# A change to a kernel

A Trainium2 kernel in Tile for eight cores. Each change is traced through the code before it is run; then its result is given, and at the end why.

## The inputs

From the reference program:

~~~python
kernel_name = 'mk_adj_ffn_d1_adj_r2_20ecc3'
~~~

The reference program's inputs, by name, type and shape, before any split over the cores:

~~~text
x: bfloat16 [128, 128, 128]
adj: bfloat16 [128, 128, 128]
L0_gnn_e_weight: bfloat16 [128, 128]
L0_gnn_Wx: bfloat16 [128, 128]
L0_gnn_Wh: bfloat16 [128, 128]
L0_gnn_b: bfloat16 [128]
L0_ffn_gate_w: bfloat16 [128, 16]
L0_ffn_gate_b: bfloat16 [16]
L0_ffn_w1: bfloat16 [16, 128, 256]
L0_ffn_b1: bfloat16 [16, 256]
L0_ffn_w2: bfloat16 [16, 256, 128]
L0_ffn_b2: bfloat16 [16, 128]
L0_ffn_gamma: bfloat16 [128]
L0_ffn_beta: bfloat16 [128]
~~~

## The kernel

This version passes the check below.

~~~python
import contextlib
from concourse import mybir, masks
import concourse.bass as bass
BF = mybir.dt.bfloat16
F32 = mybir.dt.float32
ALU = mybir.AluOpType
ACTF = mybir.ActivationFunctionType
ENG = mybir.EngineType
NB = 16
L = 128
D = 128
NE = 16
S = 8
NCH = L // S
SP_ = 32
NA = 10
NXP = 6
def input_shard_spec():
    cores = ("core_a", "core_b", "hbm")
    return {"x": (cores, None, None), "adj": (cores, None, None)}
def kernel(tc, ins, outs):
    nc = tc.nc
    x, adj = ins["x"], ins["adj"]
    out = outs[0]
    st = contextlib.ExitStack()
    with st:
        cst = st.enter_context(tc.tile_pool(name="cst", bufs=1))
        wk = st.enter_context(tc.tile_pool(name="wk", bufs=3))
        big = st.enter_context(tc.tile_pool(name="big", bufs=3))
        hp = st.enter_context(tc.tile_pool(name="hp", bufs=5))
        dr = st.enter_context(tc.tile_pool(name="dr", bufs=3, space=bass.MemoryType.DRAM))
        ppx = st.enter_context(tc.tile_pool(name="ppx", bufs=2, space=bass.MemoryType.PSUM))
        ppz = st.enter_context(tc.tile_pool(name="ppz", bufs=3, space=bass.MemoryType.PSUM))
        ppo = st.enter_context(tc.tile_pool(name="ppo", bufs=1, space=bass.MemoryType.PSUM))
        ppt = st.enter_context(tc.tile_pool(name="ppt", bufs=2, space=bass.MemoryType.PSUM))
        x_l = cst.tile([128, NB, D], BF, name="x_l")
        g_l = cst.tile([128, NB, L], BF, name="g_l")
        ew = cst.tile([128, 128], BF, name="ew")
        wx = cst.tile([128, 128], BF, name="wx")
        wh = cst.tile([128, 128], BF, name="wh")
        bvec = cst.tile([128, 1], BF, name="bvec")
        gw = cst.tile([128, NE], BF, name="gw")
        b2 = cst.tile([128, D], BF, name="b2")
        gam = cst.tile([128, D], BF, name="gam")
        bet = cst.tile([128, D], BF, name="bet")
        gbt = cst.tile([128, NE], BF, name="gbt")
        w1 = cst.tile([128, NE, 256], BF, name="w1")
        x_t = cst.tile([128, NCH, D], BF, name="x_t")
        w2 = cst.tile([128, NE, 2, D], BF, name="w2")
        for q in range(4):
            bs = slice(q * 4, q * 4 + 4)
            nc.sync.dma_start(out=x_l[:, bs, :], in_=x[bs].rearrange("b l d -> l b d"))
            nc.sync.dma_start(out=g_l[:, bs, :], in_=adj[bs].rearrange("b l d -> l b d"))
        nc.scalar.dma_start(out=ew[:], in_=ins["L0_gnn_e_weight"][:, :])
        nc.scalar.dma_start(out=wx[:], in_=ins["L0_gnn_Wx"][:, :])
        warm = cst.tile([128, 1], F32, name="warm")
        nc.vector.memset(warm[:], 0.0)
        nc.scalar.activation(warm[:], warm[:], ACTF.Tanh)
        nc.sync.dma_start(out=wh[:], in_=ins["L0_gnn_Wh"][:, :])
        nc.sync.dma_start(out=bvec[:], in_=ins["L0_gnn_b"][:].rearrange("(p o) -> p o", o=1))
        half = cst.tile([128, 4], F32, name="half")
        nc.gpsimd.memset(half[:], 0.5)
        nhalf = cst.tile([128, 1], F32, name="nhalf")
        nc.gpsimd.memset(nhalf[:], -0.5)
        idf = cst.tile([128, 128], F32, name="idf")
        masks.make_identity(nc, idf[:])
        cmat = cst.tile([128, 128], BF, name="cmat")
        nc.vector.tensor_scalar(cmat[:], idf[:], 1.0 / 128, None, ALU.subtract)
        h0 = cst.tile([128, NB], BF, name="h0")
        nc.vector.memset(h0[:], 0.0)
        ones = cst.tile([128, 512], BF, name="ones")
        nc.vector.memset(ones[:], 1.0)
        def rsq(o, v):
            nc.gpsimd.tensor_scalar(o, v, 1e-5, None, ALU.add)
            nc.gpsimd.tensor_tensor(o, o, nhalf[:], ALU.pow)
        W = cst.tile([128, 128], BF, name="W")
        xT = cst.tile([128, NCH, 128], BF, name="xT")
        P_sb = cst.tile([128, L, NB], BF, name="P_sb")
        p_e = ppt.tile([128, 128], F32, name="pt", tag="pt")
        nc.tensor.matmul(p_e[:], lhsT=ew[:], rhs=cmat[:], start=True, stop=True)
        ewT = cst.tile([128, 128], BF, name="ewT")
        nc.vector.tensor_copy(ewT[:], p_e[:])
        p_w = ppt.tile([128, 128], F32, name="pt", tag="pt")
        nc.tensor.matmul(p_w[:], lhsT=ewT[:], rhs=wx[:], start=True, stop=True)
        nc.vector.tensor_copy(W[:], p_w[:])
        pst = {}
        def prep_stats(q):
            mv = wk.tile([128, 4, 2], F32, name="mv", bufs=4)
            sums = wk.tile([128, 4], F32, name="sums", bufs=4)
            rs = wk.tile([128, 4], F32, name="rs", bufs=4)
            pst[q] = mv, sums, rs
            for j in range(4):
                b = q * 4 + j
                stt = wk.tile([128, 6], F32, name="stt", bufs=4)
                nc.vector.bn_stats(stt[:], x_l[:, b, :])
                nc.vector.bn_aggr(mv[:, j, :], stt[:])
            nc.gpsimd.tensor_scalar(rs[:], mv[:, :, 1], 1e-5, None, ALU.add)
            nc.gpsimd.tensor_tensor(rs[:], rs[:], half[:], ALU.pow)
            for j in range(4):
                b = q * 4 + j
                junk = wk.tile([128, L], BF, name="junk")
                nc.scalar.activation(junk[:], g_l[:, b, :], ACTF.Copy, accum_out=sums[:, j:j + 1])
        def prep_agg(q):
            bs = slice(q * 4, q * 4 + 4)
            mv, sums, rs = pst[q]
            ri = wk.tile([128, 4], F32, name="ri", bufs=4)
            nc.vector.scalar_tensor_tensor(ri[:], sums[:], 1e-7, rs[:], ALU.max, ALU.mult)
            rr = wk.tile([128, 4], F32, name="rr", bufs=4)
            nc.vector.reciprocal(rr[:], ri[:])
            pz = ppz.tile([128, 4, 128], F32, name="pz", tag="pz")
            xs = wk.tile([128, 4, D], BF, name="xs", bufs=4)
            nc.vector.tensor_tensor(xs[:], x_l[:, bs, :], rr[:].unsqueeze(2).to_broadcast([128, 4, D]), ALU.mult)
            for j in range(4):
                nc.tensor.matmul(pz[:, j, :], lhsT=xs[:, j, :], rhs=g_l[:, q * 4 + j, :], start=True, stop=True)
            if q < 3:
                nc.scalar.copy(P_sb[:, :, bs], pz[:].rearrange("p b m -> p m b"))
            else:
                nc.scalar.copy(P_sb[:, 0:SP_, bs], pz[:, :, 0:SP_].rearrange("p b m -> p m b"))
                nc.vector.tensor_copy(P_sb[:, SP_:, bs], pz[:, :, SP_:].rearrange("p b m -> p m b"))
        prep_stats(0)
        prep_stats(1)
        prep_agg(0)
        prep_stats(2)
        prep_agg(1)
        prep_stats(3)
        prep_agg(2)
        prep_agg(3)
        def ld_x(c):
            def f():
                nc.sync.dma_start(out=x_t[:, c, :], in_=x[:, c * S:(c + 1) * S, :].rearrange("b t d -> b (t d)"))
            return f
        for c in range(4):
            ld_x(c)()
        nc.sync.dma_start(out=gw[:], in_=ins["L0_ffn_gate_w"][:, :])
        nc.sync.dma_start(out=w1[:], in_=ins["L0_ffn_w1"].rearrange("e h f -> h e f"))
        nc.sync.dma_start(out=gbt[:], in_=ins["L0_ffn_gate_b"][:].partition_broadcast(128))
        nc.sync.dma_start(out=bet[:], in_=ins["L0_ffn_beta"][:].partition_broadcast(128))
        nc.sync.dma_start(out=w2[:], in_=ins["L0_ffn_w2"].rearrange("e (a p) h -> p e a h", p=128))
        nc.vector.memset(b2[:], 0.0)
        nc.sync.dma_start(out=b2[0:NE, :], in_=ins["L0_ffn_b2"][:, :])
        nc.sync.dma_start(out=gam[:], in_=ins["L0_ffn_gamma"][:].partition_broadcast(128))
        idb = cst.tile([128, 128], BF, name="idb")
        nc.vector.tensor_copy(idb[:], idf[:])
        bdiag = cst.tile([128, 128], BF, name="bdiag")
        nc.vector.tensor_scalar(bdiag[:], idf[:], bvec[:, 0:1], None, ALU.mult)
        amat = cst.tile([128, 128], BF, name="amat")
        nc.gpsimd.affine_select(out=amat[:], in_=idb[:], compare_op=ALU.is_ge, fill=-1.0, base=126,
                                pattern=[[0, 128]], channel_multiplier=-1)
        rmat = cst.tile([128, 128], BF, name="rmat")
        nc.vector.tensor_copy(rmat[:], idb[:])
        nc.vector.memset(rmat[:, 127:128], -1.0)
        nc.gpsimd.affine_select(out=rmat[:], in_=rmat[:], compare_op=ALU.is_ge, fill=0.0, base=126,
                                pattern=[[0, 128]], channel_multiplier=-1)
        Gp = [cst.tile([128, 128], BF, name=f"Gp{i}") for i in range(2)]
        xa = [cst.tile([128, 128], BF, name=f"xa{i}") for i in range(2)]
        for i in range(2):
            nc.vector.memset(Gp[i][:], 0.0)
            nc.vector.memset(xa[i][:], 1.0)
        w1a = cst.tile([128, NE, 256], BF, name="w1a")
        gh = cst.tile([128, NE], BF, name="gh")
        gl = cst.tile([128, NE], BF, name="gl")
        units = []
        def add(key, fn):
            units.append((key, len(units), fn))
        def aug_gate():
            p = ppt.tile([128, NE], F32, name="pt", tag="pt")
            nc.tensor.matmul(p[:], lhsT=cmat[:], rhs=gw[:], start=True, stop=True)
            nc.vector.tensor_copy(gh[:], p[:])
            nc.vector.tensor_tensor(gl[:], p[:], gh[:], ALU.subtract)
        def aug_w1(i):
            def f():
                p = ppz.tile([128, 512], F32, name="pz", tag="pz")
                nc.tensor.matmul(p[:], lhsT=amat[:], rhs=w1[:, 2 * i:2 * i + 2, :], start=True, stop=True)
                nc.vector.tensor_copy(w1a[:, 2 * i:2 * i + 2, :], p[:])
                if i == 7:
                    nc.sync.dma_start(out=w1a[127:128, :, :], in_=ins["L0_ffn_b1"].rearrange("(o e) f -> o e f", o=1))
            return f
        def tr_x(i):
            def f():
                p = ppz.tile([128, 4, 128], BF, name="pz", tag="pz")
                for j in range(4):
                    nc.tensor.transpose(p[:, j, :], x_t[:, 4 * i + j, :], idb[:])
                nc.vector.tensor_copy(xT[:, 4 * i:4 * i + 4, :], p[:])
            return f
        yT = {}
        psx = {}
        def scan_pre(k):
            def f():
                p = ppx.tile([128, SP_, NB], F32, name="px", tag="px")
                psx[k] = p
                nc.tensor.matmul(p[:], lhsT=W[:], rhs=P_sb[:, k * SP_:(k + 1) * SP_, :], start=True, stop=False,
                                 skip_group_check=True)
                nc.tensor.matmul(p[:], lhsT=bdiag[:], rhs=ones[:], start=False, stop=False, skip_group_check=True)
            return f
        def scan_step(t):
            def f():
                c, tl = divmod(t, S)
                if tl == 0:
                    yT[c] = big.tile([128, NB, S], BF, name="yT", bufs=4)
                if t == 0:
                    hprev = h0[:]
                else:
                    pc, ptl = divmod(t - 1, S)
                    hprev = yT[pc][:, :, ptl]
                ps = psx[t // SP_][:, t % SP_, :]
                nc.tensor.matmul(ps, lhsT=wh[:], rhs=hprev, start=False, stop=True, skip_group_check=True)
                nc.scalar.activation(yT[c][:, :, tl], ps, ACTF.Tanh)
            return f
        ev = [dr.tile([8, 128, D], BF, name=f"ev{c}", bufs=1) for c in range(NCH)]
        osb = [cst.tile([128, D], BF, name=f"osb{c}") for c in range(NCH)]
        env = {}
        cc = st.enter_context(tc.collective(replica_groups=[list(range(8))],
                                            shared_outs=[e[:] for e in ev], sems=8))
        def A1(c):
            def f():
                p = ppt.tile([128, 128], BF, name="pt", tag="pt")
                nc.tensor.transpose(p[:], yT[c][:].rearrange("p b t -> p (b t)"), idb[:])
                pg = ppt.tile([128, NE], F32, name="pt", tag="pt")
                yf = yT[c][:].rearrange("p b t -> p (b t)")
                nc.tensor.matmul(pg[:], lhsT=xT[:, c, :], rhs=gh[:], start=True, stop=False)
                nc.tensor.matmul(pg[:], lhsT=xT[:, c, :], rhs=gl[:], start=False, stop=False)
                nc.tensor.matmul(pg[:], lhsT=yf, rhs=gh[:], start=False, stop=False)
                nc.tensor.matmul(pg[:], lhsT=yf, rhs=gl[:], start=False, stop=True)
                x1 = wk.tile([128, D], F32, name="x1", bufs=5)
                nc.vector.tensor_tensor(x1[:], p[:], x_t[:, c, :], ALU.add)
                stt = wk.tile([128, 6], F32, name="st1")
                nc.vector.bn_stats(stt[:], x1[:])
                mv = wk.tile([128, 2], F32, name="mv1")
                nc.vector.bn_aggr(mv[:], stt[:])
                r = wk.tile([128, 1], F32, name="r1")
                rsq(r[:], mv[:, 1:2])
                lg = wk.tile([128, NE], F32, name="lg")
                nc.vector.scalar_tensor_tensor(lg[:], pg[:], r[:, 0:1], gbt[:], ALU.mult, ALU.add)
                mx = wk.tile([128, 8], F32, name="mx")
                nc.vector.max(mx[:], lg[:])
                ctr = wk.tile([128, 1], F32, name="ctr")
                nc.vector.tensor_scalar(ctr[:], mx[:, 0:1], mx[:, 1:2], -0.5, ALU.add, ALU.mult)
                th = wk.tile([128, NE], F32, name="th")
                nc.scalar.activation(th[:], lg[:], ACTF.Tanh, bias=ctr[:, 0:1])
                msk = wk.tile([128, NE], F32, name="msk")
                nc.vector.tensor_scalar(msk[:], lg[:], mx[:, 1:2], 0.5, ALU.is_ge, ALU.mult)
                nc.vector.scalar_tensor_tensor(Gp[c % 2][:, 0:NE], th[:], 1.0, msk[:], ALU.add, ALU.mult)
                xac = xa[c % 2]
                nc.vector.tensor_scalar(xac[:, 0:127], x1[:, 0:127], mv[:, 0:1], r[:, 0:1],
                                        ALU.subtract, ALU.mult)
                x1b = wk.tile([128, D], F32, name="x1b", bufs=5)
                nc.gpsimd.tensor_tensor(x1b[:], x1[:], bet[:], ALU.add)
                env[c] = dict(x1b=x1b)
            return f
        def A3(c):
            def f():
                p = ppt.tile([128, 128], BF, name="pt", tag="pt")
                nc.tensor.transpose(p[:], Gp[c % 2][:], idb[:])
                GT = big.tile([128, 128], BF, name="GT", bufs=5)
                nc.vector.tensor_copy(GT[:], p[:])
                env[c]["GT"] = GT
                wbc = big.tile([128, NE, 128], BF, name="wbc", bufs=3)
                env[c]["wbc"] = wbc
                scr = dr.tile([NE, 128], BF, name="scr")
                nc.sync.dma_start(out=scr[:], in_=GT[0:NE, :])
                nc.sync.dma_start(out=wbc[:].rearrange("p e t -> p (e t)"),
                                  in_=scr[:].rearrange("e t -> (e t)").partition_broadcast(128))
                p2 = ppt.tile([128, 128], BF, name="pt", tag="pt")
                nc.tensor.transpose(p2[:], xa[c % 2][:], idb[:])
                xaT = big.tile([128, 128], BF, name="xaT", bufs=5)
                nc.vector.tensor_copy(xaT[:], p2[:])
                env[c]["xaT"] = xaT
            return f
        def XS(c):
            def f():
                xs = big.tile([128, NA, 128], BF, name="xse", bufs=3)
                env[c]["xs"] = xs
                for en, a, b in ((nc.vector, 0, NA - NXP), (nc.gpsimd, NA - NXP, NA)):
                    en.tensor_tensor(xs[:, a:b, :], env[c]["wbc"][:, a:b, :],
                                     env[c]["xaT"][:].unsqueeze(1).to_broadcast([128, b - a, 128]), ALU.mult)
            return f
        ga = []
        for i in range(0, NA, 2):
            ga.append(("A", [(i, 0), (i, 1), (i + 1, 0), (i + 1, 1)]))
        d0 = NA
        gd = [("D", [(d0 + k, 0) for k in range(4)]), ("D", [(d0 + k, 1) for k in range(4)]),
              ("D", [(d0 + 4, 0), (d0 + 5, 0), (d0 + 4, 1), (d0 + 5, 1)])]
        groups = [gd[0], ga[0], gd[1], ga[1], ga[2], gd[2], ga[3], ga[4]]
        def Z(c, g):
            def f():
                kind, blk = groups[g]
                e_ = env[c]
                pz = ppz.tile([128, 4, 128], F32, name="pz", tag="pz")
                h = hp.tile([128, 4, 128], BF, name="h")
                e_["h", g] = h
                for j, (e, f_) in enumerate(blk):
                    rhs = e_["xaT"][:] if kind == "D" else e_["xs"][:, e, :]
                    nc.tensor.matmul(pz[:, j, :], lhsT=w1a[:, e, f_ * 128:(f_ + 1) * 128], rhs=rhs,
                                     start=True, stop=True)
                if kind == "A":
                    nc.scalar.activation(h[:, 0:2, :], pz[:, 0:2, :], ACTF.Relu)
                    nc.scalar.activation(h[:, 2:4, :], pz[:, 2:4, :], ACTF.Relu)
                else:
                    wbc = e_["wbc"]
                    e0 = blk[0][0]
                    if blk[0][1] == blk[3][1]:
                        nc.vector.scalar_tensor_tensor(h[:], pz[:], 0.0, wbc[:, e0:e0 + 4, :], ALU.max, ALU.mult)
                    else:
                        for k in range(2):
                            nc.vector.scalar_tensor_tensor(
                                h[:, 2 * k:2 * k + 2, :], pz[:, 2 * k:2 * k + 2, :], 0.0,
                                wbc[:, e0:e0 + 2, :], ALU.max, ALU.mult)
            return f
        def M2(c, g):
            def f():
                kind, blk = groups[g]
                e_ = env[c]
                if g == 0:
                    e_["po"] = ppo.tile([128, D], F32, name="po", tag="po")
                    nc.tensor.matmul(e_["po"][:], lhsT=e_["GT"][:], rhs=b2[:], start=True, stop=False)
                    nc.tensor.matmul(e_["po"][:], lhsT=e_["xaT"][:], rhs=rmat[:], start=False, stop=False)
                h = e_["h", g]
                for j, (e, f_) in enumerate(blk):
                    nc.tensor.matmul(e_["po"][:], lhsT=h[:, j, :], rhs=w2[:, e, f_, :],
                                     start=False, stop=(g == 7 and j == 3))
            return f
        def LN2(c):
            def f():
                e_ = env[c]
                y2 = wk.tile([128, D], F32, name="y2")
                nc.scalar.copy(y2[:], e_["po"][:])
                stt = wk.tile([128, 6], F32, name="st2")
                nc.vector.bn_stats(stt[:], y2[:])
                mv = wk.tile([128, 2], F32, name="mv2")
                nc.vector.bn_aggr(mv[:], stt[:])
                r = wk.tile([128, 1], F32, name="r2")
                rsq(r[:], mv[:, 1:2])
                o1 = wk.tile([128, D], F32, name="o1")
                nc.vector.scalar_tensor_tensor(o1[:], y2[:], mv[:, 0:1], gam[:], ALU.subtract, ALU.mult)
                nc.vector.scalar_tensor_tensor(osb[c][:], o1[:], r[:, 0:1], e_["x1b"][:], ALU.mult, ALU.add)
            return f
        pend = {}
        def SEND(c):
            def f():
                k = c // 2
                pend[k] = pend.get(k, 0) + cc.remote_dma_broadcast_einops(
                    ev[c][:], osb[c][:], remote_sem=cc.sems[k], repeat="R p f -> S R p f")
                if c % 2:
                    cc.wait_inc(cc.sems[k], pend[k], acquire=[ev[c - 1][:], ev[c][:]])
            return f
        def STORE(c):
            def f():
                nc.sync.dma_start(out=out[:, c * S:(c + 1) * S, :].rearrange("n t d -> n (t d)"),
                                  in_=ev[c][:].rearrange("r (b t) d -> (r b) (t d)", t=S))
            return f
        add(0.2, aug_gate)
        for i in range(4):
            add(0.3 + i * 8, tr_x(i))
            if i:
                for c in range(4 * i, 4 * i + 4):
                    add(0.4 + i * 4 + c * 0.1, ld_x(c))
        for i in range(8):
            add(1 + i * 0.6, aug_w1(i))
        TS, TF = 0.5, 5.0
        for k in range(L // SP_):
            add((k * SP_ - 6) * TS, scan_pre(k))
        for t in range(L):
            add(t * TS, scan_step(t))
        f0 = S * TS + 8.0
        for c in range(NCH):
            base = (c + 1) * S * TS
            fb = f0 + c * TF
            ab = max(base, fb - 12.0)
            add(ab + 0.01, A1(c))
            add(ab + 2.5, A3(c))
            add(max(ab + 7.5, fb - 3), XS(c))
            for g in range(8):
                add(fb + TF / 8 * g, Z(c, g))
                add(fb + TF / 8 * (g + 2.1), M2(c, g))
            add(fb + TF / 8 * 10.2, LN2(c))
            add(fb + TF / 8 * 10.3 + 2, SEND(c))
        units.sort(key=lambda u: (u[0], u[1]))
        for _, _, fn in units:
            if fn.__qualname__.find("scan_") >= 0:
                with tc.high_priority():
                    fn()
            else:
                fn()
        for c in range(NCH):
            STORE(c)()
~~~

## The check

Each version is built for the chip and then run in the instruction-level simulator with its race detector on. The run must end, and the outputs must be finite and agree with the reference within bounds. A version can fail by a data race, a semaphore race, a deadlock, NaN or inf, wrong values, a read of memory that it has not written, or a refusal by the build. The simulator fills memory that was never written with NaN and refuses most reads of bytes that still belong to an earlier tile. Tile gives a tile its slot at its first write; tiles of one tag take their slots in the order in which the code first writes them, while other ready work may be reordered; a deadlock over slots is found when the kernel is built.

## Change 1, to the kernel above

~~~diff
--- before.py
+++ after.py
@@ -14,7 +14,8 @@
 NCH = L // S
 SP_ = 32
 NA = 10
-NXP = 6
+NXP = 5
+NSEM = 8
 def input_shard_spec():
     cores = ("core_a", "core_b", "hbm")
     return {"x": (cores, None, None), "adj": (cores, None, None)}
@@ -24,6 +25,7 @@
     out = outs[0]
     st = contextlib.ExitStack()
     with st:
+        st.enter_context(tc.manual_schedule())
         cst = st.enter_context(tc.tile_pool(name="cst", bufs=1))
         wk = st.enter_context(tc.tile_pool(name="wk", bufs=3))
         big = st.enter_context(tc.tile_pool(name="big", bufs=3))
@@ -45,8 +47,13 @@
         bet = cst.tile([128, D], BF, name="bet")
         gbt = cst.tile([128, NE], BF, name="gbt")
         w1 = cst.tile([128, NE, 256], BF, name="w1")
+        w1a = cst.tile([128, NE, 256], BF, name="w1a")
         x_t = cst.tile([128, NCH, D], BF, name="x_t")
         w2 = cst.tile([128, NE, 2, D], BF, name="w2")
+        def ld_x(c):
+            def f():
+                nc.sync.dma_start(out=x_t[:, c, :], in_=x[:, c * S:(c + 1) * S, :].rearrange("b t d -> b (t d)"))
+            return f
         for q in range(4):
             bs = slice(q * 4, q * 4 + 4)
             nc.sync.dma_start(out=x_l[:, bs, :], in_=x[bs].rearrange("b l d -> l b d"))
@@ -56,50 +63,79 @@
         warm = cst.tile([128, 1], F32, name="warm")
         nc.vector.memset(warm[:], 0.0)
         nc.scalar.activation(warm[:], warm[:], ACTF.Tanh)
+        nc.sync.dma_start(out=bvec[:], in_=ins["L0_gnn_b"][:].rearrange("(p o) -> p o", o=1))
         nc.sync.dma_start(out=wh[:], in_=ins["L0_gnn_Wh"][:, :])
-        nc.sync.dma_start(out=bvec[:], in_=ins["L0_gnn_b"][:].rearrange("(p o) -> p o", o=1))
+        nc.sync.dma_start(out=gw[:], in_=ins["L0_ffn_gate_w"][:, :])
+        for c in range(4):
+            ld_x(c)()
+        nc.sync.dma_start(out=w1[:], in_=ins["L0_ffn_w1"].rearrange("e h f -> h e f"))
+        nc.sync.dma_start(out=w1a[127:128, :, :], in_=ins["L0_ffn_b1"].rearrange("(o e) f -> o e f", o=1))
+        nc.sync.dma_start(out=gbt[:], in_=ins["L0_ffn_gate_b"][:].partition_broadcast(128))
+        nc.sync.dma_start(out=bet[:], in_=ins["L0_ffn_beta"][:].partition_broadcast(128))
+        nc.sync.dma_start(out=w2[:], in_=ins["L0_ffn_w2"].rearrange("e (a p) h -> p e a h", p=128))
+        nc.vector.memset(b2[:], 0.0)
+        nc.sync.dma_start(out=b2[0:NE, :], in_=ins["L0_ffn_b2"][:, :])
+        nc.sync.dma_start(out=gam[:], in_=ins["L0_ffn_gamma"][:].partition_broadcast(128))
+        idf = cst.tile([128, 128], F32, name="idf")
+        masks.make_identity(nc, idf[:])
         half = cst.tile([128, 4], F32, name="half")
         nc.gpsimd.memset(half[:], 0.5)
         nhalf = cst.tile([128, 1], F32, name="nhalf")
         nc.gpsimd.memset(nhalf[:], -0.5)
-        idf = cst.tile([128, 128], F32, name="idf")
-        masks.make_identity(nc, idf[:])
-        cmat = cst.tile([128, 128], BF, name="cmat")
-        nc.vector.tensor_scalar(cmat[:], idf[:], 1.0 / 128, None, ALU.subtract)
         h0 = cst.tile([128, NB], BF, name="h0")
         nc.vector.memset(h0[:], 0.0)
         ones = cst.tile([128, 512], BF, name="ones")
         nc.vector.memset(ones[:], 1.0)
+        Gp = [cst.tile([128, 128], BF, name=f"Gp{i}") for i in range(2)]
+        xa = [cst.tile([128, 128], BF, name=f"xa{i}") for i in range(2)]
+        for i in range(2):
+            nc.vector.memset(Gp[i][:], 0.0)
+            nc.vector.memset(xa[i][:], 1.0)
+        cmat = cst.tile([128, 128], BF, name="cmat")
+        nc.vector.tensor_scalar(cmat[:], idf[:], 1.0 / 128, None, ALU.subtract)
+        idb = cst.tile([128, 128], BF, name="idb")
+        nc.vector.tensor_copy(idb[:], idf[:])
+        amat = cst.tile([128, 128], BF, name="amat")
+        nc.gpsimd.affine_select(out=amat[:], in_=idb[:], compare_op=ALU.is_ge, fill=-1.0, base=126,
+                                pattern=[[0, 128]], channel_multiplier=-1)
+        rmat = cst.tile([128, 128], BF, name="rmat")
+        nc.vector.tensor_copy(rmat[:], idb[:])
+        nc.vector.memset(rmat[:, 127:128], -1.0)
+        nc.gpsimd.affine_select(out=rmat[:], in_=rmat[:], compare_op=ALU.is_ge, fill=0.0, base=126,
+                                pattern=[[0, 128]], channel_multiplier=-1)
+        bdiag = cst.tile([128, 128], BF, name="bdiag")
+        gh = cst.tile([128, NE], BF, name="gh")
+        gl = cst.tile([128, NE], BF, name="gl")
+        W = cst.tile([128, 128], BF, name="W")
+        xT = cst.tile([128, NCH, 128], BF, name="xT")
+        P_sb = cst.tile([128, L, NB], BF, name="P_sb")
         def rsq(o, v):
             nc.gpsimd.tensor_scalar(o, v, 1e-5, None, ALU.add)
             nc.gpsimd.tensor_tensor(o, o, nhalf[:], ALU.pow)
-        W = cst.tile([128, 128], BF, name="W")
-        xT = cst.tile([128, NCH, 128], BF, name="xT")
-        P_sb = cst.tile([128, L, NB], BF, name="P_sb")
-        p_e = ppt.tile([128, 128], F32, name="pt", tag="pt")
-        nc.tensor.matmul(p_e[:], lhsT=ew[:], rhs=cmat[:], start=True, stop=True)
-        ewT = cst.tile([128, 128], BF, name="ewT")
-        nc.vector.tensor_copy(ewT[:], p_e[:])
-        p_w = ppt.tile([128, 128], F32, name="pt", tag="pt")
-        nc.tensor.matmul(p_w[:], lhsT=ewT[:], rhs=wx[:], start=True, stop=True)
-        nc.vector.tensor_copy(W[:], p_w[:])
         pst = {}
+        def fuse_w():
+            p_e = ppt.tile([128, 128], F32, name="pt", tag="pt")
+            nc.tensor.matmul(p_e[:], lhsT=ew[:], rhs=cmat[:], start=True, stop=True)
+            ewT = cst.tile([128, 128], BF, name="ewT")
+            nc.scalar.copy(ewT[:], p_e[:])
+            p_w = ppt.tile([128, 128], F32, name="pt", tag="pt")
+            nc.tensor.matmul(p_w[:], lhsT=ewT[:], rhs=wx[:], start=True, stop=True)
+            nc.scalar.copy(W[:], p_w[:])
         def prep_stats(q):
             mv = wk.tile([128, 4, 2], F32, name="mv", bufs=4)
             sums = wk.tile([128, 4], F32, name="sums", bufs=4)
             rs = wk.tile([128, 4], F32, name="rs", bufs=4)
             pst[q] = mv, sums, rs
+            stt = wk.tile([128, 4, 6], F32, name="stt", bufs=4)
             for j in range(4):
-                b = q * 4 + j
-                stt = wk.tile([128, 6], F32, name="stt", bufs=4)
-                nc.vector.bn_stats(stt[:], x_l[:, b, :])
-                nc.vector.bn_aggr(mv[:, j, :], stt[:])
+                nc.vector.bn_stats(stt[:, j, :], x_l[:, q * 4 + j, :])
+            for j in range(4):
+                nc.vector.bn_aggr(mv[:, j, :], stt[:, j, :])
             nc.gpsimd.tensor_scalar(rs[:], mv[:, :, 1], 1e-5, None, ALU.add)
             nc.gpsimd.tensor_tensor(rs[:], rs[:], half[:], ALU.pow)
             for j in range(4):
-                b = q * 4 + j
                 junk = wk.tile([128, L], BF, name="junk")
-                nc.scalar.activation(junk[:], g_l[:, b, :], ACTF.Copy, accum_out=sums[:, j:j + 1])
+                nc.scalar.activation(junk[:], g_l[:, q * 4 + j, :], ACTF.Copy, accum_out=sums[:, j:j + 1])
         def prep_agg(q):
             bs = slice(q * 4, q * 4 + 4)
             mv, sums, rs = pst[q]
@@ -117,48 +153,30 @@
             else:
                 nc.scalar.copy(P_sb[:, 0:SP_, bs], pz[:, :, 0:SP_].rearrange("p b m -> p m b"))
                 nc.vector.tensor_copy(P_sb[:, SP_:, bs], pz[:, :, SP_:].rearrange("p b m -> p m b"))
+        yT = {}
+        psx = {}
+        def scan_bias(k):
+            def f():
+                p = ppx.tile([128, SP_, NB], F32, name="px", tag="px")
+                psx[k] = p
+                nc.tensor.matmul(p[:], lhsT=bdiag[:], rhs=ones[:], start=True, stop=False, skip_group_check=True)
+            return f
+        def scan_pre(k, lo=0, hi=SP_):
+            def f():
+                nc.tensor.matmul(psx[k][:, lo:hi, :], lhsT=W[:], rhs=P_sb[:, k * SP_ + lo:k * SP_ + hi, :],
+                                 start=False, stop=False, skip_group_check=True)
+            return f
         prep_stats(0)
         prep_stats(1)
+        fuse_w()
         prep_agg(0)
         prep_stats(2)
         prep_agg(1)
         prep_stats(3)
+        nc.vector.tensor_scalar(bdiag[:], idf[:], bvec[:, 0:1], None, ALU.mult)
+        scan_bias(0)()
         prep_agg(2)
         prep_agg(3)
-        def ld_x(c):
-            def f():
-                nc.sync.dma_start(out=x_t[:, c, :], in_=x[:, c * S:(c + 1) * S, :].rearrange("b t d -> b (t d)"))
-            return f
-        for c in range(4):
-            ld_x(c)()
-        nc.sync.dma_start(out=gw[:], in_=ins["L0_ffn_gate_w"][:, :])
-        nc.sync.dma_start(out=w1[:], in_=ins["L0_ffn_w1"].rearrange("e h f -> h e f"))
-        nc.sync.dma_start(out=gbt[:], in_=ins["L0_ffn_gate_b"][:].partition_broadcast(128))
-        nc.sync.dma_start(out=bet[:], in_=ins["L0_ffn_beta"][:].partition_broadcast(128))
-        nc.sync.dma_start(out=w2[:], in_=ins["L0_ffn_w2"].rearrange("e (a p) h -> p e a h", p=128))
-        nc.vector.memset(b2[:], 0.0)
-        nc.sync.dma_start(out=b2[0:NE, :], in_=ins["L0_ffn_b2"][:, :])
-        nc.sync.dma_start(out=gam[:], in_=ins["L0_ffn_gamma"][:].partition_broadcast(128))
-        idb = cst.tile([128, 128], BF, name="idb")
-        nc.vector.tensor_copy(idb[:], idf[:])
-        bdiag = cst.tile([128, 128], BF, name="bdiag")
-        nc.vector.tensor_scalar(bdiag[:], idf[:], bvec[:, 0:1], None, ALU.mult)
-        amat = cst.tile([128, 128], BF, name="amat")
-        nc.gpsimd.affine_select(out=amat[:], in_=idb[:], compare_op=ALU.is_ge, fill=-1.0, base=126,
-                                pattern=[[0, 128]], channel_multiplier=-1)
-        rmat = cst.tile([128, 128], BF, name="rmat")
-        nc.vector.tensor_copy(rmat[:], idb[:])
-        nc.vector.memset(rmat[:, 127:128], -1.0)
-        nc.gpsimd.affine_select(out=rmat[:], in_=rmat[:], compare_op=ALU.is_ge, fill=0.0, base=126,
-                                pattern=[[0, 128]], channel_multiplier=-1)
-        Gp = [cst.tile([128, 128], BF, name=f"Gp{i}") for i in range(2)]
-        xa = [cst.tile([128, 128], BF, name=f"xa{i}") for i in range(2)]
-        for i in range(2):
-            nc.vector.memset(Gp[i][:], 0.0)
-            nc.vector.memset(xa[i][:], 1.0)
-        w1a = cst.tile([128, NE, 256], BF, name="w1a")
-        gh = cst.tile([128, NE], BF, name="gh")
-        gl = cst.tile([128, NE], BF, name="gl")
         units = []
         def add(key, fn):
             units.append((key, len(units), fn))
@@ -167,36 +185,23 @@
             nc.tensor.matmul(p[:], lhsT=cmat[:], rhs=gw[:], start=True, stop=True)
             nc.vector.tensor_copy(gh[:], p[:])
             nc.vector.tensor_tensor(gl[:], p[:], gh[:], ALU.subtract)
-        def aug_w1(i):
-            def f():
-                p = ppz.tile([128, 512], F32, name="pz", tag="pz")
-                nc.tensor.matmul(p[:], lhsT=amat[:], rhs=w1[:, 2 * i:2 * i + 2, :], start=True, stop=True)
-                nc.vector.tensor_copy(w1a[:, 2 * i:2 * i + 2, :], p[:])
-                if i == 7:
-                    nc.sync.dma_start(out=w1a[127:128, :, :], in_=ins["L0_ffn_b1"].rearrange("(o e) f -> o e f", o=1))
-            return f
-        def tr_x(i):
-            def f():
-                p = ppz.tile([128, 4, 128], BF, name="pz", tag="pz")
-                for j in range(4):
-                    nc.tensor.transpose(p[:, j, :], x_t[:, 4 * i + j, :], idb[:])
-                nc.vector.tensor_copy(xT[:, 4 * i:4 * i + 4, :], p[:])
-            return f
-        yT = {}
-        psx = {}
-        def scan_pre(k):
-            def f():
-                p = ppx.tile([128, SP_, NB], F32, name="px", tag="px")
-                psx[k] = p
-                nc.tensor.matmul(p[:], lhsT=W[:], rhs=P_sb[:, k * SP_:(k + 1) * SP_, :], start=True, stop=False,
-                                 skip_group_check=True)
-                nc.tensor.matmul(p[:], lhsT=bdiag[:], rhs=ones[:], start=False, stop=False, skip_group_check=True)
+        def aug_w1(e):
+            def f():
+                p = ppz.tile([128, 256], F32, name="pz", tag="pz")
+                nc.tensor.matmul(p[:], lhsT=amat[:], rhs=w1[:, e, :], start=True, stop=True)
+                nc.vector.tensor_copy(w1a[0:127, e, :], p[0:127, :])
+            return f
+        def tr_x(c):
+            def f():
+                p = ppt.tile([128, 128], BF, name="pt", tag="pt")
+                nc.tensor.transpose(p[:], x_t[:, c, :], idb[:])
+                nc.vector.tensor_copy(xT[:, c, :], p[:])
             return f
         def scan_step(t):
             def f():
                 c, tl = divmod(t, S)
                 if tl == 0:
-                    yT[c] = big.tile([128, NB, S], BF, name="yT", bufs=4)
+                    yT[c] = big.tile([128, NB, S], BF, name="yT", bufs=5)
                 if t == 0:
                     hprev = h0[:]
                 else:
@@ -208,71 +213,90 @@
             return f
         ev = [dr.tile([8, 128, D], BF, name=f"ev{c}", bufs=1) for c in range(NCH)]
         osb = [cst.tile([128, D], BF, name=f"osb{c}") for c in range(NCH)]
-        env = {}
+        env = {c: {} for c in range(NCH)}
+        po_all = ppo.tile([128, 2, D], F32, name="po")
         cc = st.enter_context(tc.collective(replica_groups=[list(range(8))],
-                                            shared_outs=[e[:] for e in ev], sems=8))
-        def A1(c):
-            def f():
+                                            shared_outs=[e[:] for e in ev], sems=NSEM))
+        def stage_a(c, ab):
+            e_ = env[c]
+            def a0():
                 p = ppt.tile([128, 128], BF, name="pt", tag="pt")
-                nc.tensor.transpose(p[:], yT[c][:].rearrange("p b t -> p (b t)"), idb[:])
+                yf = yT[c][:].rearrange("p b t -> p (b t)")
+                nc.tensor.transpose(p[:], yf, idb[:])
                 pg = ppt.tile([128, NE], F32, name="pt", tag="pt")
-                yf = yT[c][:].rearrange("p b t -> p (b t)")
                 nc.tensor.matmul(pg[:], lhsT=xT[:, c, :], rhs=gh[:], start=True, stop=False)
                 nc.tensor.matmul(pg[:], lhsT=xT[:, c, :], rhs=gl[:], start=False, stop=False)
                 nc.tensor.matmul(pg[:], lhsT=yf, rhs=gh[:], start=False, stop=False)
                 nc.tensor.matmul(pg[:], lhsT=yf, rhs=gl[:], start=False, stop=True)
-                x1 = wk.tile([128, D], F32, name="x1", bufs=5)
-                nc.vector.tensor_tensor(x1[:], p[:], x_t[:, c, :], ALU.add)
-                stt = wk.tile([128, 6], F32, name="st1")
-                nc.vector.bn_stats(stt[:], x1[:])
-                mv = wk.tile([128, 2], F32, name="mv1")
-                nc.vector.bn_aggr(mv[:], stt[:])
-                r = wk.tile([128, 1], F32, name="r1")
-                rsq(r[:], mv[:, 1:2])
-                lg = wk.tile([128, NE], F32, name="lg")
-                nc.vector.scalar_tensor_tensor(lg[:], pg[:], r[:, 0:1], gbt[:], ALU.mult, ALU.add)
-                mx = wk.tile([128, 8], F32, name="mx")
-                nc.vector.max(mx[:], lg[:])
-                ctr = wk.tile([128, 1], F32, name="ctr")
+                e_["p"], e_["pg"] = p, pg
+            def a1():
+                x1 = e_["x1"] = wk.tile([128, D], F32, name="x1", bufs=3)
+                nc.vector.tensor_tensor(x1[:], e_["p"][:], x_t[:, c, :], ALU.add)
+            def a2():
+                stt = e_["st"] = wk.tile([128, 6], F32, name="st1")
+                nc.vector.bn_stats(stt[:], e_["x1"][:])
+            def a3():
+                mv = e_["mv"] = wk.tile([128, 2], F32, name="mv1")
+                nc.vector.bn_aggr(mv[:], e_["st"][:])
+            def a4():
+                r = e_["r"] = wk.tile([128, 1], F32, name="r1")
+                rsq(r[:], e_["mv"][:, 1:2])
+            def a4b():
+                e_["x1b"] = wk.tile([128, D], F32, name="x1b", bufs=6)
+                nc.gpsimd.tensor_tensor(e_["x1b"][:], e_["x1"][:], bet[:], ALU.add)
+            def a5():
+                lg = e_["lg"] = wk.tile([128, NE], F32, name="lg")
+                nc.vector.scalar_tensor_tensor(lg[:], e_["pg"][:], e_["r"][:, 0:1], gbt[:], ALU.mult, ALU.add)
+            def a6():
+                mx = e_["mx"] = wk.tile([128, 8], F32, name="mx")
+                nc.vector.max(mx[:], e_["lg"][:])
+            def a7():
+                nc.vector.tensor_scalar(xa[c % 2][:, 0:127], e_["x1"][:, 0:127], e_["mv"][:, 0:1], e_["r"][:, 0:1],
+                                        ALU.subtract, ALU.mult)
+            def a8():
+                ctr = e_["ctr"] = wk.tile([128, 1], F32, name="ctr")
+                mx = e_["mx"]
                 nc.vector.tensor_scalar(ctr[:], mx[:, 0:1], mx[:, 1:2], -0.5, ALU.add, ALU.mult)
-                th = wk.tile([128, NE], F32, name="th")
-                nc.scalar.activation(th[:], lg[:], ACTF.Tanh, bias=ctr[:, 0:1])
-                msk = wk.tile([128, NE], F32, name="msk")
-                nc.vector.tensor_scalar(msk[:], lg[:], mx[:, 1:2], 0.5, ALU.is_ge, ALU.mult)
-                nc.vector.scalar_tensor_tensor(Gp[c % 2][:, 0:NE], th[:], 1.0, msk[:], ALU.add, ALU.mult)
-                xac = xa[c % 2]
-                nc.vector.tensor_scalar(xac[:, 0:127], x1[:, 0:127], mv[:, 0:1], r[:, 0:1],
-                                        ALU.subtract, ALU.mult)
-                x1b = wk.tile([128, D], F32, name="x1b", bufs=5)
-                nc.gpsimd.tensor_tensor(x1b[:], x1[:], bet[:], ALU.add)
-                env[c] = dict(x1b=x1b)
-            return f
-        def A3(c):
-            def f():
+            def a9():
+                msk = e_["msk"] = wk.tile([128, NE], F32, name="msk")
+                nc.vector.tensor_scalar(msk[:], e_["lg"][:], e_["mx"][:, 1:2], 0.5, ALU.is_ge, ALU.mult)
+            def a10():
+                th = e_["th"] = wk.tile([128, NE], F32, name="th")
+                nc.scalar.activation(th[:], e_["lg"][:], ACTF.Tanh, bias=e_["ctr"][:, 0:1])
+            def a11():
+                nc.vector.scalar_tensor_tensor(Gp[c % 2][:, 0:NE], e_["th"][:], 1.0, e_["msk"][:], ALU.add, ALU.mult)
+            def a12():
+                p2 = ppt.tile([128, 128], BF, name="pt", tag="pt")
+                nc.tensor.transpose(p2[:], xa[c % 2][:], idb[:])
+                e_["p2"] = p2
+            def a13():
+                e_["xaT"] = big.tile([128, 128], BF, name="xaT", bufs=5)
+                nc.scalar.copy(e_["xaT"][:], e_["p2"][:])
+            def a14():
                 p = ppt.tile([128, 128], BF, name="pt", tag="pt")
                 nc.tensor.transpose(p[:], Gp[c % 2][:], idb[:])
-                GT = big.tile([128, 128], BF, name="GT", bufs=5)
-                nc.vector.tensor_copy(GT[:], p[:])
-                env[c]["GT"] = GT
-                wbc = big.tile([128, NE, 128], BF, name="wbc", bufs=3)
-                env[c]["wbc"] = wbc
+                e_["p3"] = p
+            def a15():
+                e_["GT"] = big.tile([128, 128], BF, name="GT", bufs=5)
+                nc.scalar.copy(e_["GT"][:], e_["p3"][:])
+            def a16():
+                wbc = e_["wbc"] = big.tile([128, NE, 128], BF, name="wbc", bufs=3)
                 scr = dr.tile([NE, 128], BF, name="scr")
-                nc.sync.dma_start(out=scr[:], in_=GT[0:NE, :])
+                nc.sync.dma_start(out=scr[:], in_=e_["GT"][0:NE, :])
                 nc.sync.dma_start(out=wbc[:].rearrange("p e t -> p (e t)"),
                                   in_=scr[:].rearrange("e t -> (e t)").partition_broadcast(128))
-                p2 = ppt.tile([128, 128], BF, name="pt", tag="pt")
-                nc.tensor.transpose(p2[:], xa[c % 2][:], idb[:])
-                xaT = big.tile([128, 128], BF, name="xaT", bufs=5)
-                nc.vector.tensor_copy(xaT[:], p2[:])
-                env[c]["xaT"] = xaT
-            return f
-        def XS(c):
-            def f():
-                xs = big.tile([128, NA, 128], BF, name="xse", bufs=3)
-                env[c]["xs"] = xs
-                for en, a, b in ((nc.vector, 0, NA - NXP), (nc.gpsimd, NA - NXP, NA)):
-                    en.tensor_tensor(xs[:, a:b, :], env[c]["wbc"][:, a:b, :],
-                                     env[c]["xaT"][:].unsqueeze(1).to_broadcast([128, b - a, 128]), ALU.mult)
+            for d, f in ((0.05, a0), (0.4, a1), (0.65, a2), (0.95, a3), (1.15, a4), (1.9, a4b), (2.1, a5), (2.35, a6),
+                         (2.4, a7), (2.7, a8), (2.75, a9), (2.95, a10), (2.9, a12), (3.2, a13), (3.4, a11),
+                         (3.6, a14), (3.8, a15), (4.1, a16)):
+                add(ab + d, f)
+        def XS(c, i):
+            def f():
+                if i == 0:
+                    env[c]["xs"] = big.tile([128, NA, 128], BF, name="xse", bufs=2)
+                n = NA - NXP
+                en, a, b = ((nc.vector, 0, n), (nc.gpsimd, n, n + 2), (nc.gpsimd, n + 2, NA))[i]
+                en.tensor_tensor(env[c]["xs"][:, a:b, :], env[c]["wbc"][:, a:b, :],
+                                 env[c]["xaT"][:].unsqueeze(1).to_broadcast([128, b - a, 128]), ALU.mult)
             return f
         ga = []
         for i in range(0, NA, 2):
@@ -281,105 +305,116 @@
         gd = [("D", [(d0 + k, 0) for k in range(4)]), ("D", [(d0 + k, 1) for k in range(4)]),
               ("D", [(d0 + 4, 0), (d0 + 5, 0), (d0 + 4, 1), (d0 + 5, 1)])]
         groups = [gd[0], ga[0], gd[1], ga[1], ga[2], gd[2], ga[3], ga[4]]
-        def Z(c, g):
+        def Z(c, g, k):
             def f():
                 kind, blk = groups[g]
                 e_ = env[c]
-                pz = ppz.tile([128, 4, 128], F32, name="pz", tag="pz")
-                h = hp.tile([128, 4, 128], BF, name="h")
-                e_["h", g] = h
-                for j, (e, f_) in enumerate(blk):
+                if k == 0:
+                    e_["pz", g] = ppz.tile([128, 4, 128], F32, name="pz", tag="pz")
+                    e_["h", g] = hp.tile([128, 4, 128], BF, name="h")
+                pz, h = e_["pz", g], e_["h", g]
+                lo, hi = 2 * k, 2 * k + 2
+                for j in range(lo, hi):
+                    e, f_ = blk[j]
                     rhs = e_["xaT"][:] if kind == "D" else e_["xs"][:, e, :]
                     nc.tensor.matmul(pz[:, j, :], lhsT=w1a[:, e, f_ * 128:(f_ + 1) * 128], rhs=rhs,
                                      start=True, stop=True)
+                e0 = blk[0][0]
                 if kind == "A":
-                    nc.scalar.activation(h[:, 0:2, :], pz[:, 0:2, :], ACTF.Relu)
-                    nc.scalar.activation(h[:, 2:4, :], pz[:, 2:4, :], ACTF.Relu)
-                else:
-                    wbc = e_["wbc"]
-                    e0 = blk[0][0]
-                    if blk[0][1] == blk[3][1]:
-                        nc.vector.scalar_tensor_tensor(h[:], pz[:], 0.0, wbc[:, e0:e0 + 4, :], ALU.max, ALU.mult)
-                    else:
-                        for k in range(2):
-                            nc.vector.scalar_tensor_tensor(
-                                h[:, 2 * k:2 * k + 2, :], pz[:, 2 * k:2 * k + 2, :], 0.0,
-                                wbc[:, e0:e0 + 2, :], ALU.max, ALU.mult)
-            return f
-        def M2(c, g):
+                    nc.scalar.activation(h[:, lo:hi, :], pz[:, lo:hi, :], ACTF.Relu)
+                elif blk[0][1] != blk[3][1]:
+                    nc.vector.scalar_tensor_tensor(h[:, lo:hi, :], pz[:, lo:hi, :], 0.0,
+                                                   e_["wbc"][:, e0:e0 + 2, :], ALU.max, ALU.mult)
+                elif k == 1:
+                    nc.vector.scalar_tensor_tensor(h[:], pz[:], 0.0, e_["wbc"][:, e0:e0 + 4, :], ALU.max, ALU.mult)
+            return f
+        def M2(c, g, k):
             def f():
                 kind, blk = groups[g]
                 e_ = env[c]
-                if g == 0:
-                    e_["po"] = ppo.tile([128, D], F32, name="po", tag="po")
-                    nc.tensor.matmul(e_["po"][:], lhsT=e_["GT"][:], rhs=b2[:], start=True, stop=False)
-                    nc.tensor.matmul(e_["po"][:], lhsT=e_["xaT"][:], rhs=rmat[:], start=False, stop=False)
+                po = po_all[:, c % 2, :]
+                if g == 0 and k == 0:
+                    nc.tensor.matmul(po, lhsT=e_["GT"][:], rhs=b2[:], start=True, stop=False, skip_group_check=True)
+                    nc.tensor.matmul(po, lhsT=e_["xaT"][:], rhs=rmat[:], start=False, stop=False,
+                                     skip_group_check=True)
                 h = e_["h", g]
-                for j, (e, f_) in enumerate(blk):
-                    nc.tensor.matmul(e_["po"][:], lhsT=h[:, j, :], rhs=w2[:, e, f_, :],
-                                     start=False, stop=(g == 7 and j == 3))
-            return f
-        def LN2(c):
-            def f():
-                e_ = env[c]
-                y2 = wk.tile([128, D], F32, name="y2")
-                nc.scalar.copy(y2[:], e_["po"][:])
-                stt = wk.tile([128, 6], F32, name="st2")
-                nc.vector.bn_stats(stt[:], y2[:])
-                mv = wk.tile([128, 2], F32, name="mv2")
-                nc.vector.bn_aggr(mv[:], stt[:])
-                r = wk.tile([128, 1], F32, name="r2")
-                rsq(r[:], mv[:, 1:2])
-                o1 = wk.tile([128, D], F32, name="o1")
-                nc.vector.scalar_tensor_tensor(o1[:], y2[:], mv[:, 0:1], gam[:], ALU.subtract, ALU.mult)
-                nc.vector.scalar_tensor_tensor(osb[c][:], o1[:], r[:, 0:1], e_["x1b"][:], ALU.mult, ALU.add)
-            return f
+                for j in (2 * k, 2 * k + 1):
+                    e, f_ = blk[j]
+                    nc.tensor.matmul(po, lhsT=h[:, j, :], rhs=w2[:, e, f_, :],
+                                     start=False, stop=(g == 7 and j == 3), skip_group_check=True)
+            return f
+        def stage_o(c, lb):
+            e_ = env[c]
+            def l0():
+                y2 = e_["y2"] = wk.tile([128, D], F32, name="y2")
+                nc.scalar.copy(y2[:], po_all[:, c % 2, :])
+            def l1():
+                stt = e_["st2"] = wk.tile([128, 6], F32, name="st2")
+                nc.vector.bn_stats(stt[:], e_["y2"][:])
+            def l2():
+                mv = e_["mv2"] = wk.tile([128, 2], F32, name="mv2")
+                nc.vector.bn_aggr(mv[:], e_["st2"][:])
+            def l3():
+                r = e_["r2"] = wk.tile([128, 1], F32, name="r2")
+                rsq(r[:], e_["mv2"][:, 1:2])
+            def l4():
+                o1 = e_["o1"] = wk.tile([128, D], F32, name="o1")
+                nc.vector.scalar_tensor_tensor(o1[:], e_["y2"][:], e_["mv2"][:, 0:1], gam[:],
+                                               ALU.subtract, ALU.mult)
+            def l5():
+                nc.vector.scalar_tensor_tensor(osb[c][:], e_["o1"][:], e_["r2"][:, 0:1], e_["x1b"][:],
+                                               ALU.mult, ALU.add)
+            for d, f in ((0, l0), (0.3, l1), (0.65, l2), (0.85, l3), (0.9, l4), (1.65, l5), (2.0, SEND(c)),
+                         (6.5, STORE(c))):
+                add(lb + d, f)
         pend = {}
         def SEND(c):
             def f():
-                k = c // 2
+                k = c * NSEM // NCH
                 pend[k] = pend.get(k, 0) + cc.remote_dma_broadcast_einops(
                     ev[c][:], osb[c][:], remote_sem=cc.sems[k], repeat="R p f -> S R p f")
-                if c % 2:
-                    cc.wait_inc(cc.sems[k], pend[k], acquire=[ev[c - 1][:], ev[c][:]])
+                if c == NCH - 1 or (c + 1) * NSEM // NCH != k:
+                    cc.wait_inc(cc.sems[k], pend[k], acquire=[ev[d][:] for d in range(NCH) if d * NSEM // NCH == k])
             return f
         def STORE(c):
             def f():
                 nc.sync.dma_start(out=out[:, c * S:(c + 1) * S, :].rearrange("n t d -> n (t d)"),
                                   in_=ev[c][:].rearrange("r (b t) d -> (r b) (t d)", t=S))
             return f
-        add(0.2, aug_gate)
-        for i in range(4):
-            add(0.3 + i * 8, tr_x(i))
-            if i:
-                for c in range(4 * i, 4 * i + 4):
-                    add(0.4 + i * 4 + c * 0.1, ld_x(c))
-        for i in range(8):
-            add(1 + i * 0.6, aug_w1(i))
-        TS, TF = 0.5, 5.0
-        for k in range(L // SP_):
-            add((k * SP_ - 6) * TS, scan_pre(k))
+        TF = 5.1
+        T0 = 0.455
+        f0 = S * T0 + 9.8
+        n0 = int(f0 / T0)
+        t1 = (f0 + (NCH - 1) * TF - 11.5 - n0 * T0) / (L - n0)
+        def ts(n):
+            return n * T0 if n <= n0 else n0 * T0 + (n - n0) * t1
+        add(-0.5, scan_pre(0, 0, 8))
+        add(-0.1, scan_pre(0, 8, SP_))
+        add(-0.05, aug_gate)
+        for c in range(4):
+            add(0.1 + c * 0.3, tr_x(c))
+        for c in range(4, NCH):
+            add(ts(c * S) - 8, ld_x(c))
+            add(ts(c * S), tr_x(c))
+        for i in range(16):
+            add((1.5 + i * 0.45), aug_w1((i + 10) % 16))
+        for k in range(1, L // SP_):
+            add(ts(k * SP_) - 6, scan_bias(k))
+            add(ts(k * SP_) - 5, scan_pre(k))
         for t in range(L):
-            add(t * TS, scan_step(t))
-        f0 = S * TS + 8.0
+            add(ts(t), scan_step(t))
         for c in range(NCH):
-            base = (c + 1) * S * TS
             fb = f0 + c * TF
-            ab = max(base, fb - 12.0)
-            add(ab + 0.01, A1(c))
-            add(ab + 2.5, A3(c))
-            add(max(ab + 7.5, fb - 3), XS(c))
+            ab = max(ts((c + 1) * S), fb - 12.5)
+            stage_a(c, ab)
+            for i in range(3):
+                add(max(ab + 9.2, fb - 3) + 0.9 * max(0, i - 1), XS(c, i))
+            G8 = TF / 8
             for g in range(8):
-                add(fb + TF / 8 * g, Z(c, g))
-                add(fb + TF / 8 * (g + 2.1), M2(c, g))
-            add(fb + TF / 8 * 10.2, LN2(c))
-            add(fb + TF / 8 * 10.3 + 2, SEND(c))
+                for k in range(2):
+                    add(fb + G8 * (g + k / 2), Z(c, g, k))
+                    add(fb + G8 * (g + 2.65 + k / 2), M2(c, g, k))
+            stage_o(c, fb + G8 * 10.4)
         units.sort(key=lambda u: (u[0], u[1]))
         for _, _, fn in units:
-            if fn.__qualname__.find("scan_") >= 0:
-                with tc.high_priority():
-                    fn()
-            else:
-                fn()
-        for c in range(NCH):
-            STORE(c)()
+            fn()
~~~

### Trace

1. Hunks in order.
- Constants: `NXP` goes 6 to 5, `NSEM = 8` is new.
- `tc.manual_schedule()` is entered.
- `w1a` and `ld_x` move up. The weight loads move up, and the `b1` row is loaded into `w1a[127:128]` early.
- The constants are regrouped and `fuse_w` is formed. `stt` becomes `[128, 4, 6]`.
- The scan preparation splits into `scan_bias` (start=True) and `scan_pre` (start=False).
- `aug_w1` works per expert on rows 0:127. `tr_x` works per chunk in tag `pt`. `yT` has 5 buffers.
- `po_all [128, 2, D]` replaces the `po` tiles. Stage A becomes a0..a16. `xse` has 2 buffers, and `Z` and `M2` work in halves.
- `stage_o` carries l0..l5, `SEND` and `STORE`. The final `STORE` loop is gone, `tc.high_priority()` is gone, and the keys are new.

2. Keys by hand. `f0 = 8*0.455 + 9.8 = 13.44`, `n0 = 29`, `n0*T0 = 13.195`. `t1 = (13.44+76.5-11.5-13.195)/99 = 0.659`. So ts(8)=3.64, ts(16)=7.28, ts(24)=10.92, ts(32)=15.17, ts(128)=78.44. `fb = 13.44 + 5.1c`, and `ab = max(ts(8c+8), 0.94+5.1c)`, giving 3.64, 7.28, 11.14, 16.24, ..., 78.44.

3. Does every byte of `w1a` have a writer before `Z`? The DMA writes row 127. `w1a[0:127, e, :]` comes from `aug_w1((i+10)%16)`, i=0..15, which covers all experts by key 1.5+15*0.45=8.25, before Z(0,0,0) at 13.44. The two writers touch disjoint partitions, so the new order leaves row 127 intact.

4. Scan bank. `scan_bias` writes all 512 fp32 columns with start=True, setting the bits. `scan_pre` and the steps then accumulate. For k=0, the bias precedes `prep_agg(2)`, and `scan_pre(0,0,8)` at -0.5 and (0,8,32) at -0.1 follow `prep_agg(3)`. For k=1 the bias is at 9.17, the pre at 10.17 and step 32 at 15.17. For k=2 the bias is at 30.26, long after step 31 at 14.51 last used that slot. The PSUM page's first-matmul rule is kept.

5. `po_all`: can one half's start=True spoil the other? It occupies 1 KiB of one bank, and the Trainium skill's "PSUM — Partial Sum Buffer" says first_mm clears the bits of the whole bank, not its data. The last matmul of chunk c is at fb+G8*10.15, l0's read is at fb+G8*10.4, and the next start is at fb+G8*10.65. Group c is complete before the clear. The PE write against the ACT read of that same bank lies within one tile, where Tile orders same-bank pairs of two engines.

6. Slots of `h`, 5 buffers: made at g, freed after M2 half 1 at g+3.15, so 4 are live. `xse`, 2: made at fb-3, last read fb+4.78, third made at fb+7.2. `wbc`, 3: made at fb-8.4, last read fb+3.5, fourth made at fb+6.9. `x1b` lives about 18.9 over a period of 5.1, so 4 of 6. `yT`: chunk c's last reader a0 is at ab+0.05, well before ts(8c+40). All fit.

7. Tag `pt`, 2 slots. a0(c) takes two at ab+0.05. The first frees at a1, ab+0.4, and the second at a5, ab+2.1. `tr_x` keys from 15.17 to 73.17 never fall between a0 and a1 of any chunk: for c=9, tr_x(10) is at 46.806 and a0 at 46.89; for c=10, tr_x(11) is at 52.078 and a0 at 52.128. Between chunks 0 and 1: a14(0) is at 7.24, a0(1) at 7.33, a15(0) at 7.44. So `pg` of chunk 1 needs the slot of p3(0), whose reader `nc.scalar.copy(e_["GT"][:], e_["p3"][:])` is written later. On separate queues this clears: ACT's a15 waits on a14 only, and the ACT scan step ahead of it (t=16, key 7.28) waits on a PE matmul ahead of a0(1). Whether `manual_schedule` takes slots in global or per-engine order is not printed. This remains possible, not certain.

8. Stage A order: a7 (2.4) precedes a12 (2.9); a8 (2.7) precedes a10 (2.95); a9 and a10 precede a11 (3.4), then a14. Each `e_[...]` name is assigned before it is read. `XS` third part: c=0 at 13.74 against first A group 14.08; c=15 at 88.54 against 90.58. `NXP = 5` splits the ten slabs as 0:5, 5:7, 7:10 with no gap.

9. Semaphores. `k = c * NSEM // NCH` is c//2. For c=0: k=0, and (0+1)*8//16 = 0 equals k, so no wait is written. For c=1: (2*8)//16 = 1 differs, so `wait_inc(cc.sems[0], pend[0], acquire=[ev[0], ev[1]])` is written. For c=14, (15*8)//16=7 equals k=7, no wait. For c=15, the wait covers 14 and 15. So the only acquire for an even chunk sits in the SEND of the following odd chunk, as in the old pairing.

10. Where is `STORE` now? `(2.0, SEND(c)), (6.5, STORE(c))` are relative to `lb = fb + G8*10.4 = fb + 6.63`. For c=0: lb=20.07, SEND(0) 22.07, STORE(0) 26.57. For c=1: lb=25.17, SEND(1) 27.17. STORE(0) is therefore written before the only wait that acquires `ev[0]`. A middle pair, c=6 and 7: lb(6)=50.67, STORE(6) 57.17, SEND(7) 55.77+2=57.77; same reversal. Last pair: lb(14)=91.47, STORE(14) 97.97, SEND(15) 98.57; same again. Odd chunks come after their wait.

11. Does anything else order the read `in_=ev[c][:]` after arrival? The remote writers are eight cores, and `cc.sems[k]` is the only signal of their data. At STORE(0) no wait on `cc.sems[0]` has been emitted; even a local dependency on core 0's own broadcast would say nothing about the seven other writers. The DMA page states that only the completion semaphore orders a DMA that reads what another DMA wrote. The deleted loop, which put all STOREs after all SENDs, was what ordered these reads. The 4.5 key units between SEND(0) and STORE(0) are a hope about time, with no edge on the other cores' arrivals behind them.

12. Weighing. Eight even chunks read DRAM that remote cores write, with no wait between. The missing edge exists on every schedule, so the race detector should report remote writes of `ev[0]` against the output DMA's read. If the data had not arrived, the same fault would show as unwritten DRAM or NaN, and that ranks second. The `pt` overlap of step 7 could be refused earlier as a slot deadlock, but it rests on unseen scheduler behaviour and ranks third. The forecast is a failure by a data race on `ev` of an even chunk.

Verdict before the run: it fails with a data race (chance of passing: 4 in 100).

### Result

The version failed with a data race.

~~~text
concourse.bass_interp.WorkerRaceCondition: Worker process crashed during simulation: 1 (exit code 1), 2 (exit code 1), 3 (exit code 1), 6 (exit code 1), 7 (exit code 1), 8 (exit code 1)
Worker 1 raised bass_rust.RaceCondition: Multi-core race on ev0_351: prior op issued by core 5, current op issued by core 0 (detected on core 0)
READ(ev0_351) without proper synchronization with prior op WRITE(ev0_351) that updates collective_0_88 to 2, but this READ only waited on collective_0_88 >= 0. The current op is SDMA packets on HWDGE queue of SP (qSPDynamicHW) engines 0,1,2,3,4,5,6,7,8,9,10,11,12,13,14,15 (#36 on engine 0).
Prior Instruction I-916 :  PL RemoteDMABroadcastHostgenTriggerAnt wait:S[monotonic_255]>=R[Pool_monotonic_255_cnt] out=[dt.bfloat16@ev0_351_set:[[1, 1], [1, 131072]]] in=[dt.bfloat16@osb0_367_set:[[128, 128], [1, 128]]] contiguous_bytes=256 remote_sem=101 remote_sem_name=collective_0_88 local_sem_update=SyncUpdate(sync_type='semaphore', id=122, ant_name='DMAHOSTGEN1_88', update_mode='sem-add-imm', update_value=16, update_reg=None) src_stride_d=0 src_stride_i=262144 src_stride_j=0 dst_stride_s=32768 dst_stride_i=256 dst_stride_j=0 dim_i=128 dim_j=1 dst_shared=False cce=0 cce_dtype=0 replica_gro [cut]
Current Instruction I-1072 :  SP DMACopy wait:S[DMAHOSTGEN0_88]>=16 out=[dt.bfloat16@out_set:[[16384, 128], [1, 1024]]] in=[dt.bfloat16@ev0_351_set:[[1024, 128], [1, 1024]]] queue=qSPDynamicHW mode=Copy oob_is_err=True cce_op=AluOpType.bypass single_packet=False ant_dge_precooked=False  update:S[DMAHW6_88]+=16 layer=timed_kernel
Prior Instruction Traceback:
File "kernel.py", line 420, in kernel
fn()
File "kernel.py", line 374, in f
pend[k] = pend.get(k, 0) + cc.remote_dma_broadcast_einops(
~~~

## Trying a fix

Step 10 found it. The message's READ is STORE(0) on core 0, I-1072; the prior WRITE of `ev0_351` is core 5's broadcast, adding 2 to `collective_0_88`. `>= 0` is the missing acquire; `DMAHOSTGEN0_88` does not cover core 5. STORE(c) needs a key beyond SEND(c+1), at 5.1 + 2.0 = 7.1.

~~~diff
--- before.py
+++ after.py
@@ -366,5 +366,5 @@
                                                ALU.mult, ALU.add)
             for d, f in ((0, l0), (0.3, l1), (0.65, l2), (0.85, l3), (0.9, l4), (1.65, l5), (2.0, SEND(c)),
-                         (6.5, STORE(c))):
+                         (7.5, STORE(c))):
                 add(lb + d, f)
         pend = {}
~~~

At 7.5 every even STORE is written after the odd chunk's SEND, whose wait_inc acquires both buffers; for chunks 14 and 15 the keys are 98.57 and 98.97. Odd stores still follow their own wait. The store now holds the SP queue until both sends of all cores arrive, but everything SEND(c+1) needs is written earlier, so no cycle is seen. A second race or wrong values hidden by the early stop is the remaining risk. Chance of passing: 87 in 100.

The patched version passed the check.

The run confirms that placing each even `STORE` behind the odd `SEND` removes the race, and no second fault appeared; the patched version was not run on a chip. The patch cures the fault and keeps the stores interleaved. It gives up one key unit on every `STORE`; the odd ones had no need of it, since their own `SEND` already came first. A key raised for even chunks alone in `stage_o` would also do, untried.

## Why change 1 failed

The rule is that of `cc.wait_inc`: as called here it only declares a coming count, and of this core's reads and writes of the `acquire=` buffers only the later ones wait for it. A read written before the declaration gets no wait from it, however late the data comes. Before change 1, the final loop wrote every `STORE` after all units, so after every `SEND` and its declaration.

On a chip this is harmful as well (not run): nothing holds the output DMA until the other cores' rows land, so it can copy stale bytes of `ev0` to `out`. The DMA page says a DMA reading what another wrote needs the completion semaphore.

The trace in hindsight. Steps 9 to 11 decided it, and they hold.

Step 6 is false for some chunks. "made at fb-3" for `xse`: c=0 has max(3.64+9.2, 10.44) = 12.84, which is fb-0.6. "made at fb-8.4" for `wbc`: c=0 has 3.64+4.1 = 7.74, fb-5.7. `x1b` does not live about 18.9 for c=0: it is written at 5.54 and last read at 21.72, about 16.2. The slot counts still hold.

Step 7 left its `pt` doubt to unseen slot order; the build reached simulation, and the patched version keeps those lines and passes, so no slot deadlock occurs there. Step 12's unwritten-data alternative was not reported.

To carry over. When a read or write of a remotely written buffer is moved earlier, or its `wait_inc` later, compare the two places in program order. Where several chunks share one semaphore, check each chunk, since the declaration may come only with the last of a group, as it does here.
